# A change to a kernel

A Trainium2 kernel in raw Bass. Each change is traced through the code before it is run; then its result is given, and at the end why.

## The inputs

From the reference program:

~~~python
kernel_name = 'mk_seq_preln_d1_jaxref_r8_61f6dc'
_drawn_inputs = setup_inputs
def setup_inputs(seed: int=0):
    np.random.seed(seed)
    _w = jnp.asarray
    def _L0_attn_setup():
        import jax, jax.numpy as jnp
        import numpy as np
        N_HEADS = 16
        HEAD_DIM = 64
        ROPE_THETA = 10000.0
        EPS = 1e-06
        def _rmsnorm(x, w):
            rms = jnp.sqrt(jnp.mean(jnp.square(x), axis=-1, keepdims=True) + EPS)
            return x / rms * w
        def _rope(x, cos, sin):
            x1, x2 = jnp.split(x, 2, axis=-1)
            return jnp.concatenate([x1 * cos - x2 * sin, x1 * sin + x2 * cos], axis=-1)
        key = jax.random.key(seed)
        ks = jax.random.split(key, 3)
        B, T, C = (2, 256, 128)
        x = jax.random.normal(ks[0], (B, T, C), dtype=jnp.float32)
        wqkv = jax.random.normal(ks[1], (3 * N_HEADS * HEAD_DIM, C), dtype=jnp.float32) * C ** (-0.5)
        wo = jax.random.normal(ks[2], (C, N_HEADS * HEAD_DIM), dtype=jnp.float32) * (N_HEADS * HEAD_DIM) ** (-0.5)
        q_norm_w = jnp.ones((HEAD_DIM,), dtype=jnp.float32)
        k_norm_w = jnp.ones((HEAD_DIM,), dtype=jnp.float32)
        return {'x': x, 'wqkv': wqkv, 'wo': wo, 'q_norm_w': q_norm_w, 'k_norm_w': k_norm_w}
    _L0_attn_in = _L0_attn_setup()
    def _L0_ffn_setup():
        import math
        import jax, jax.numpy as jnp
        import numpy as np
        NUM_EXPERTS = 16
        TOP_K = 2
        CAPACITY_FACTOR = 1.25
        key = jax.random.key(seed)
        k1, k2, k3, k4 = jax.random.split(key, 4)
        d, dff, E = (128, 512, NUM_EXPERTS)
        x = jax.random.normal(k1, (4, 256, d), dtype=jnp.float32)
        router_w = jax.random.normal(k2, (E, d), dtype=jnp.float32) * d ** (-0.5)
        router_b = jnp.zeros((E,), dtype=jnp.float32)
        w1 = jax.random.normal(k3, (E, d, dff), dtype=jnp.float32) * 0.02
        b1 = jnp.zeros((E, dff), dtype=jnp.float32)
        w2 = jax.random.normal(k4, (E, dff, d), dtype=jnp.float32) * 0.02
        b2 = jnp.zeros((E, d), dtype=jnp.float32)
        return {'x': x, 'router_w': router_w, 'router_b': router_b, 'w1': w1, 'b1': b1, 'w2': w2, 'b2': b2}
    _L0_ffn_in = _L0_ffn_setup()
    _d = {'L0_attn_x': _L0_attn_in['x'], 'L0_attn_wqkv': _L0_attn_in['wqkv'], 'L0_attn_wo': _L0_attn_in['wo'], 'L0_attn_q_norm_w': _L0_attn_in['q_norm_w'], 'L0_attn_k_norm_w': _L0_attn_in['k_norm_w'], 'L0_ffn_router_w': _L0_ffn_in['router_w'], 'L0_ffn_router_b': _L0_ffn_in['router_b'], 'L0_ffn_w1': _L0_ffn_in['w1'], 'L0_ffn_b1': _L0_ffn_in['b1'], 'L0_ffn_w2': _L0_ffn_in['w2'], 'L0_ffn_b2': _L0_ffn_in['b2']}
    _x0 = _d['L0_attn_x']
    _d['L0_attn_x'] = jax.random.normal(jax.random.fold_in(jax.random.key(seed), 1), (8, 512, 128), dtype=_x0.dtype)
    del _x0
    return _d
def setup_inputs(seed=0):
    import zlib
    import numpy as np
    out = dict(_drawn_inputs(seed))
    spreads = {'L0_attn_q_norm_w': (1.0, 0.2),
     'L0_attn_k_norm_w': (1.0, 0.2),
     'L0_ffn_router_b': (0.0, 0.294),
     'L0_ffn_b1': (0.0, 0.455),
     'L0_ffn_b2': (0.0, 0.1)}
    factors = {}
    for name, (base, spread) in spreads.items():
        noise = np.random.default_rng([zlib.crc32(name.encode()), seed]).standard_normal(out[name].shape)
        drawn = base * np.exp(spread * noise) if base else spread * noise
        out[name] = jnp.asarray(drawn.astype(out[name].dtype))
    for name, factor in factors.items():
        out[name] = (out[name] * factor).astype(out[name].dtype)
    return out
~~~

## The kernel

This version passes the check below. Parts that the changes do not touch are left out, as marked.

~~~python
import concourse.bass as bass
from concourse import mybir
from contextlib import ExitStack
F32 = mybir.dt.float32
BF16 = mybir.dt.bfloat16
U32 = mybir.dt.uint32
ALU = mybir.AluOpType
ACT = mybir.ActivationFunctionType
AX = mybir.AxisListType
P = 128
B, T, C = 8, 512, 128
H, D = 16, 64
TPB = T // P
NT = B * TPB
# ... lines 15 to 18 left out
E, F, TOPK = 16, 512, 2
FC = F // P
CAP = -(-5 * B * T * TOPK // (4 * E))
# ... lines 22 to 27 stand in the diff
CHAIN = 15
PROB_OFF = [P * q * (q + 1) // 2 for q in range(TPB)]
PROB_COLS = P * TPB * (TPB + 1) // 2
PLAIN, NORM, PROJECT_OUT, NORM2, ROUTE, SCATTER = "plain", "norm", "project_out", "norm2", "route", "scatter"
class Step:
    def __init__(self, number, phase, extra=PLAIN, batch=0):
        self.number, self.phase, self.extra, self.batch = number, phase, extra, batch
# ... lines 35 to 37 left out
    def slot(self, offset):
# ... lines 39 to 43 left out
        for k, extra in enumerate((NORM, PLAIN, PLAIN, PLAIN, PROJECT_OUT, NORM2, ROUTE, SCATTER)):
# ... lines 45 to 47 left out
def has_unit(step, offset):
    return not isinstance(step.number, int) or 0 <= step.number + offset < UNITS
# ... lines 50 to 55 left out
def settle(eng, s_mark):
    eng.sem_inc(s_mark, 1)
def wait(eng, sem, value):
    if isinstance(value, int) and value <= 0:
# ... lines 60 to 68 stand in the diff
        def sb(name, shape, dt=F32):
            return ctx.enter_context(nc.sbuf_tensor(name, shape, dt))
        def psum(name, shape, dt=F32):
            return inner.enter_context(nc.psum_tensor(name, shape, dt))
        def sem(name):
            return ctx.enter_context(nc.semaphore(name))
        inner = ctx.enter_context(ExitStack())
        def sba(name, shape, dt=F32):
            return inner.enter_context(nc.sbuf_tensor(name, shape, dt))
        x = sb("x", [P, NT, C])
        routed = sb("routed", [P, 6, NT])
        ident = sb("ident", [P, P])
# ... lines 81 to 96 left out
        rot = sba("rot", [P, TPB, 2 * P])
        swp = sba("swp", [P, TPB, 2 * P])
# ... lines 99 to 104 left out
        probT = sba("probT", [P, 2, TPB, T])
        invT = sba("invT", [P, T])
        outT = sba("outT", [P, NP, T])
        yT = sba("yT", [P, T])
# ... lines 109 to 115 stand in the diff
        half = sba("half", [P, 1])
        stats = sba("stats", [P, TPB, 6])
        mv = sba("mv", [P, TPB, 2])
# ... lines 119 to 125 stand in the diff
        cand = sba("cand", [P, TPB, E])
        pick = sba("pick", [P, TOPK, TPB, E])
# ... lines 128 to 132 left out
        slot = sba("slot", [P, TOPK, TPB])
# ... lines 134 to 138 left out
        bank_m = psum("bank_m", [P, 512])
# ... lines 140 to 142 left out
        s_x = sem("s_x")
        s_const = sem("s_const")
        s_mark = sem("s_mark")
# ... lines 146 to 164 left out
        s_cos = sem("s_cos")
        s_sin = sem("s_sin")
        s_rope = sem("s_rope")
# ... lines 168 to 187 left out
        s_counted = sem("s_counted")
        s_at = sem("s_at")
# ... lines 190 to 197 stand in the diff
            return t[:, :, :].rearrange("p t (a h d) -> p (t a) h d", a=2, h=2)
        def table(t):
# ... lines 200 to 202 left out
        with nc.Block() as block:
            @block.sync
            def _(sp):
                sp.dma_start(x[:, 0:TPB, :], x_tiles[:, 0, :, :]).then_inc(s_x, 16)
                sp.dma_start(wqkv[:, :, :], wqkv_in).then_inc(s_wqkv, 16)
                for dst, src in ((normw[:, 0, :], qw_in.rearrange("(a d) -> a d", a=1).to_broadcast([P, D])),
                                 (normw[:, 1, :], kw_in.rearrange("(a d) -> a d", a=1).to_broadcast([P, D])),
                                 (cost[:, :, :], cos_in), (sint[:, :, :], sin_in)):
                    sp.dma_start(dst, src).then_inc(s_tables, 16)
                for dst, src in ((wo[:, :, :], wo_in), (rw[:, :], rw_in),
                                 (rb[:, :], rb_in.rearrange("(a n) -> a n", a=1).to_broadcast([P, E]))):
                    sp.dma_start(dst, src).then_inc(s_load, 16)
                with sp.Fori(1, B) as b:
                    sp.wait_ge(s_x, b * 16)
# ... lines 217 to 226 stand in the diff
                g.memset(ident[:, :], 0.0)
                g.memset(identb[:, :], 0.0)
# ... lines 229 to 236 left out
                for m in (ident, identb):
                    g.affine_select(out=m[:, :], in_=m[:, :], compare_op=ALU.not_equal, fill=1.0, base=0,
                                    pattern=[[-1, P]], channel_multiplier=1)
                g.affine_select(out=causal[:, :], in_=causal[:, :], compare_op=ALU.is_ge, fill=MASKED, base=0,
                                pattern=[[-1, P]], channel_multiplier=1)
                g.affine_select(out=before[:, :], in_=before[:, :], compare_op=ALU.is_gt, fill=0.0, base=0,
                                pattern=[[1, P]], channel_multiplier=-1).then_inc(s_const, 1)
                pool.wait_ge(s_const, 2)
                def ln_rstd(count):
                    pool.wait_ge(s_mv, count + 1)
                    g.tensor_tensor(out=lnv[:, :], in0=mv[:, :, 1], in1=eps[:, 1:2].to_broadcast([P, TPB]),
                                    op=ALU.add).then_inc(s_lnv, 1)
                    pool.wait_ge(s_lnv, count + 1)
                    g.tensor_tensor(out=lnr[:, :], in0=lnv[:, :], in1=half[:, 0:1].to_broadcast([P, TPB]),
                                    op=ALU.pow).then_inc(s_lnr, 1)
                def scatter(b):
                    pool.wait_ge(s_at, b + 1)
                    for i in range(TPB):
# ... lines 255 to 279 stand in the diff
                        g.tensor_tensor(out=ssv[:, :], in0=ss[:, :], in1=eps[:, 0:1].to_broadcast([P, 16]),
                                        op=ALU.add).then_inc(s_ssv, 1)
# ... lines 282 to 285 left out
                        src, dst, tab = by_head(sc), by_head(swp), table(sinw)
# ... lines 287 to 290 left out
                        last.then_inc(s_sin, 1)
                    if step.extra == SCATTER:
                        pool.wait_ge(s_scat, b * (16 * TPB * TOPK) + 16 * TPB * TOPK)
                        pool.sem_inc(s_sent, 1)
# ... lines 295 to 297 left out
            def _(dve):
                v = nc.vector
                chain = [0]
                def ln_stats(count, b):
                    for i in range(TPB):
                        last = v.bn_stats(stats[:, i, :], row(b, i))
                    last.then_inc(s_bn, 1)
                    dve.wait_ge(s_bn, count + 1)
                    settle(dve, s_mark)
                    for i in range(TPB):
                        last = v.bn_aggr(mv[:, i, :], stats[:, i, :])
                    last.then_inc(s_mv, 1)
# ... lines 310 to 325 stand in the diff
                    v.scalar_tensor_tensor(out=cosw[:, :, a, :], in0=cost[:, :, :], scalar=scale,
                                           in1=normw[:, a, None, :].to_broadcast([P, TPB, D]), op0=ALU.mult, op1=ALU.mult)
# ... lines 328 to 333 left out
                def project_out(b):
                    dve.wait_ge(s_yt, b + 1)
                    v.tensor_tensor(out=tiles_of(x, b), in0=tiles_of(x, b),
                                    in1=bank_m[:, :].rearrange("p (t c) -> p t c", c=C), op=ALU.add).then_inc(s_x2, 1)
                def add_router_bias(b):
                    dve.wait_ge(s_load, 16 * 3)
                    dve.wait_ge(s_router, b + 1)
                    v.tensor_tensor(out=logits[:, :, :], in0=bank_m[:, 0:TPB * E].rearrange("p (t e) -> p t e", e=E),
                                    in1=rb[:, None, :].to_broadcast([P, TPB, E]), op=ALU.add).then_inc(s_logits, 1)
                def then(b, ins):
                    chain[0] += 1
                    ins.then_inc(s_r, 1)
                    dve.wait_ge(s_r, b * CHAIN + chain[0])
                def over_experts(t):
                    return t[:, :, None].to_broadcast([P, TPB, E])
                def choose(b, k):
# ... lines 350 to 362 left out
                    else:
                        v.tensor_tensor(out=either[:, :, :], in0=pick[:, 0, :, :], in1=pick[:, 1, :, :],
                                        op=ALU.add).then_inc(s_either, 1)
                def count_places(b):
                    dve.wait_ge(s_counts, b + 1)
                    then(b, v.tensor_tensor(out=pos[:, :, :], in0=bank_m[:, 0:TPB * E].rearrange("p (t e) -> p t e", e=E),
                                            in1=taken[:, None, :].to_broadcast([P, TPB, E]), op=ALU.add))
                    v.tensor_tensor(out=taken[:, :], in0=bank_m[:, TPB * E:(TPB + 1) * E], in1=taken[:, :],
# ... lines 371 to 376 stand in the diff
                    v.scalar_tensor_tensor(out=slot[:, :, :], in0=choice[:, 2:4, :], scalar=float(CAP),
                                           in1=choice[:, 4:6, :], op0=ALU.mult, op1=ALU.add)
                    then(b, v.tensor_scalar(over[:, :, :], choice[:, 4:6, :], float(CAP), float(2 * SLOTS),
                                            ALU.is_ge, ALU.mult))
                    v.scalar_tensor_tensor(out=scatter_at[:, :, :], in0=slot[:, :, :], scalar=float(SLOTS),
                                           in1=over[:, :, :], op0=ALU.add, op1=ALU.add).then_inc(s_at, 1)
                    v.tensor_copy(routed[:, :, b * TPB:(b + 1) * TPB] if isinstance(b, int) else
                                  routed[:, :, bass.ds(b * TPB, TPB)], choice[:, :, :]).then_inc(s_routed, 1)
                    assert chain[0] == CHAIN
                for step in attention_steps(dve):
                    n, b = step.number, step.batch
                    for q in range(4):
# ... lines 389 to 392 left out
                        if q == 1 and has_unit(step, -1):
                            wait(dve, s_exp, n * 4)
# ... lines 395 to 406 stand in the diff
                        if (q - LAG) % 4 in (1, 2) and has_tile(step, q, LAG):
                            r = (q - LAG) % 4
                            wait(dve, s_pt, n * 4 + (q - LAG + 1))
# ... lines 410 to 415 stand in the diff
                            v.tensor_tensor(out=outT[:, step.pair(-1), :], in0=bank_o[:, :], in1=invT[:, :], op=ALU.mult).then_inc(s_outT, 1)
                        if q == 3 and has_unit(step, 2):
                            wait(dve, s_rstd, n + 3)
                            wait(dve, s_sin, n + 2)
                            v.tensor_tensor(
                                out=qk_heads(sc), in0=raw[:, step.slot(2), :, 0:2 * P].rearrange("p t (a d) -> p t a d", d=D),
# ... lines 422 to 457 stand in the diff
                count_places(B - 1)
                place_tokens(B - 1)
            @block.scalar
            def _(act):
                a = nc.scalar
                def normed_out(count):
                    act.wait_ge(s_lnT, count + 1)
                    a.activation(xnT[:, :], bank_m[:, :], ACT.Copy).then_inc(s_xnT, 1)
# ... lines 466 to 469 left out
                def normed_x2(b):
                    act.wait_ge(s_lnT, 2 * B if isinstance(b, int) else b * 2 + 3)
                    a.activation(xn2T[:, :, :], bank_m[:, :].rearrange("p (t k) -> p t k", k=P), ACT.Copy).then_inc(s_xn2T, 1)
                for step in attention_steps(act):
                    n, par, b = step.number, step.parity, step.batch
                    up = (par + 1) % 2
                    def exp_tile(q):
                        if has_unit(step, 0):
                            wait(act, s_negm, n * 4 + (q + 1))
                            for h in range(2):
                                last = a.activation(prob_tile(h, q), bank_s[:, q % 2, h, 0:(q + 1) * P], ACT.Exp,
                                                    bias=negm[:, q, h:h + 1], accum_out=psums[:, par, q, h:h + 1])
                            last.then_inc(s_exp, 1)
                    def projected(i):
                        if has_unit(step, 2):
                            wait(act, s_proj, n * 4 + (i + 9))
                            a.activation(raw[:, step.slot(2), i, :], bank_m[:, 0:QKV], ACT.Copy).then_inc(s_raw, 1)
                    def qk_out(w):
                        if has_unit(step, 1):
                            wait(act, s_qkTp, n * 2 + (3 + w))
                            a.activation(qkT[:, up, w, :], bank_m[:, :], ACT.Copy).then_inc(s_qkT, 1)
# ... lines 491 to 500 left out
                    if step.extra == PROJECT_OUT:
                        attention_projected(b)
                    if has_unit(step, 2):
# ... lines 504 to 514 stand in the diff
                            wait(act, s_inv, n)
                        a.activation(probT[:, :, 0, 0:P], bank_t[:, :, 0:P], ACT.Copy).then_inc(s_probA, 1)
                    if has_unit(step, -1):
# ... lines 518 to 524 stand in the diff
                normed_x2(B - 1)
            @block.tensor
            def _(pe):
                t = nc.tensor
                pe.sem_inc(s_pv, 1)
                pe.wait_ge(s_const, 2)
# ... lines 531 to 537 stand in the diff
                    for p in pairs:
                        last = t.matmul(bank_o[:, :], wo[:, p, :], outT[:, p, :], start=(p == 0), stop=(p == NP - 1),
                                        skip_group_check=True)
                    return last
# ... lines 542 to 556 left out
                def router(b):
                    pe.wait_ge(s_xn2T, b + 1)
                    for i in range(TPB):
                        last = t.matmul(bank_m[:, i * E:(i + 1) * E], xn2T[:, i, :], rw[:, :], start=True, stop=True)
                    last.then_inc(s_router, 1)
                for step in attention_steps(pe):
                    n, par, b = step.number, step.parity, step.batch
                    up = (par + 1) % 2
                    def scores(q):
                        if not has_unit(step, 0):
                            return
                        if q == 0:
                            wait(pe, s_qkT, n * 2 + 2)
                        wait(pe, s_exp, n * 4 + (q - 1))
                        keys = (q + 1) * P
                        for h in range(2):
                            t.matmul(bank_s[:, q % 2, h, 0:keys], qkT[D * h:D * h + D, par, 0, q * P:keys],
                                     qkT[D * h:D * h + D, par, 1, 0:keys], start=True, stop=False, skip_group_check=True)
                        for h in range(2):
                            last = t.matmul(bank_s[:, q % 2, h, q * P:keys], identb[:, :], causal[:, :],
                                            start=False, stop=True, skip_group_check=True)
                        last.then_inc(s_scores, 1)
# ... lines 579 to 612 left out
                    def values():
                        if not has_unit(step, -1):
                            return
                        wait(pe, s_rinvw, n)
                        wait(pe, s_probA, n * 2)
                        wait(pe, s_probT, n * 2)
                        if step.extra == PROJECT_OUT:
                            wait(pe, s_yT, b + 1)
                        for j in range(TPB):
                            for h in range(2):
                                last = t.matmul(bank_o[D * h:D * h + D, j * P:T], raw[:, step.slot(-1), j, 2 * P + D * h:2 * P + D * h + D],
                                                probT[:, h, j, j * P:T], start=(j == 0), stop=(j == TPB - 1),
                                                skip_group_check=True)
                        last.then_inc(s_pv, 1)
                    def inverse_sums():
                        if not has_unit(step, -1):
                            return
                        for i in range(TPB):
                            last = t.transpose(bank_t[:, i // 2, (i % 2 + 1) * P:(i % 2 + 2) * P],
                                               rinvw[:, i, :, :].rearrange("p h d -> p (h d)"), ident[:, :])
                        last.then_inc(s_inv, 1)
                    def qk_transposed(w):
# ... lines 635 to 638 left out
                        else:
                            wait(pe, s_rope, n + 2)
# ... lines 641 to 666 left out
                    if step.extra == PROJECT_OUT:
                        project_out(range(NP // 2, NP)).then_inc(s_y, 1)
                    project(3)
                    scores(2)
                    if step.extra in (NORM, PROJECT_OUT, NORM2, ROUTE):
                        wait(pe, s_raw, n * 4 + 12)
                        if step.extra == NORM:
                            normed(b * 2 - 1, xn)
# ... lines 675 to 713 stand in the diff
        def psum(name, shape, dt=F32):
            return ctx.enter_context(nc.psum_tensor(name, shape, dt))
        def sem(name):
            return ctx.enter_context(nc.semaphore(name))
# ... lines 718 to 731 stand in the diff
        hT = sb("hT", [P, 2, FC, CAP])
        ye = sb("ye", [P, 2, SJ, C])
        rows = [sb(f"rows{k}", [P, 2, TPB, C]) for k in range(TOPK)]
        res = sb("res", [P, 2, TPB, C])
        bank_x = psum("bank_x", [P, 2, 512])
        bank_h = psum("bank_h", [P, 2, 2, 512])
        bank_y = psum("bank_y", [P, 2, 512])
        s_load = sem("s_load2")
# ... lines 740 to 746 stand in the diff
        s_xTp = sem("s_xTp")
        s_xT = sem("s_xT")
# ... lines 749 to 751 left out
        s_ye = sem("s_ye")
        s_store = [sem("s_store0"), sem("s_store1")]
        s_rows = [sem("s_rows0"), sem("s_rows1")]
        s_mid = sem("s_mid")
        s_res = sem("s_res")
        s_out = [sem("s_out0"), sem("s_out1")]
        with nc.Block() as block:
            @block.sync
            def _(sp):
                for dst, src in ((b1[:, :], b1_in),
                                 (b2[:, :, :].rearrange("p e c -> p (e c)"),
                                  b2_in.rearrange("(a e) c -> a (e c)", a=1).to_broadcast([P, E * C]))):
                    sp.dma_start(dst, src).then_inc(s_load, 16)
                def load_slots(e, par):
                    src = packed_view[:, e] if isinstance(e, int) else \
                        packed_view[:, bass.ds(e, 1)].rearrange("p e j c -> p (e j) c")
                    sp.dma_start(xe[:, par, :, :], src).then_inc(s_xe[par], 16)
                def load_w1(e, par):
                    src = w1_in[e] if isinstance(e, int) else w1_in[bass.ds(e, 1)].rearrange("e p f -> p (e f)")
                    sp.dma_start(w1[:, par, :], src).then_inc(s_w1[par], 16)
                def load_w2(e, par):
# ... lines 773 to 784 stand in the diff
                sp.wait_ge(s_scat, 16 * TOPK * NT)
                for e in range(2):
                    load_slots(e, e)
# ... lines 788 to 826 stand in the diff
                steps = [0]
                dve.sem_inc(s_ye, 1)
                def then(ins):
# ... lines 830 to 837 stand in the diff
                dve.wait_ge(s_load, 32)
# ... lines 839 to 851 stand in the diff
                for k in range(TOPK):
                    then(v.tensor_tensor(out=tmp[k][:, :], in0=gate[k][:, :], in1=kept[k][:, :], op=ALU.mult))
                then(v.tensor_tensor(out=denom[:, :], in0=tmp[0][:, :], in1=tmp[1][:, :], op=ALU.add))
                then(v.tensor_scalar(denom[:, :], denom[:, :], 1e-9, None, ALU.add))
                then(v.reciprocal(gap[:, :], denom[:, :]))
                for k in range(TOPK):
# ... lines 858 to 864 stand in the diff
                                        in0=bank_y[:, part, 0:n * C].rearrange("p (j c) -> p j c", c=C),
                                        in1=bias[:, None, :].to_broadcast([P, n, C]), op=ALU.add).then_inc(s_ye, 1)
# ... lines 867 to 873 left out
                        add_bias(k * 2 + par, par)
                for par in range(2):
                    add_bias(E - 2 + par, par)
                def combine(k, par):
                    dve.wait_ge(s_rows[par], k * (16 * TPB * TOPK) + 16 * TPB * TOPK)
                    wait(dve, s_out[par], k * 16)
                    def column(t, i):
                        n = k * (2 * TPB) + (par * TPB + i)
                        return t[:, n:n + 1] if isinstance(n, int) else t[:, bass.ds(n, 1)]
# ... lines 883 to 892 left out
                    last.then_inc(s_res, 1)
# ... lines 894 to 899 left out
            def _(act):
# ... lines 901 to 904 left out
                with act.Fori(0, E // 2) as k:
                    for par in range(2):
                        e = k * 2 + par
                        for c in range(FC):
                            for hf in range(2):
                                act.wait_ge(s_hp, e * 8 + (2 * c + hf + 1))
                                settle(act, s_mark)
                                a.activation(hT[:, par, c, hf * HALF:(hf + 1) * HALF], bank_h[:, c % 2, hf, 0:HALF],
                                             ACT.Gelu, bias=b1[:, bass.ds(e * FC + c, 1)]).then_inc(s_h, 1)
            @block.tensor
            def _(pe):
                t = nc.tensor
                def slots_in(e, par):
# ... lines 918 to 924 stand in the diff
                    pe.wait_ge(s_w1[par], e * 8 + (16 - 8 * par))
# ... lines 926 to 930 left out
                def outputs(e, par):
                    pe.wait_ge(s_h, e * 8 + 8)
                    pe.wait_ge(s_w2[par], e * 8 + (16 - 8 * par))
                    wait(pe, s_ye, e * 2 + 1)
# ... lines 935 to 986 left out
~~~

## The check

Each version is built for the chip and then run in the instruction-level simulator with its race detector on. The run must end, and the outputs must be finite and agree with the reference within bounds. A version can fail by a data race, a semaphore race, a deadlock, NaN or inf, wrong values, a read of memory that it has not written, or a refusal by the build. The simulator fills memory that was never written with NaN and refuses most reads of bytes that still belong to an earlier tile. The race detector takes semaphore waits and drains, with what follows from them, as order. Queue order serves between TensorE's matmuls and transposes, except in the row-tile case below; on another engine it does not order a compute instruction's write after an earlier compute instruction's read, whatever the distance. It also counts as data races, when nothing orders them, two engines on one PSUM bank and 32-partition quadrant, reads included; two matmuls from different row tiles of one tiling mode into one bank and quadrant; and two Pool instructions in which different Q7 cores both read or both write the same 16 partitions, the cores being counted from each operand's start partition. A wait on an engine's compute instruction covers its earlier compute instructions. Most reads of SBUF or PSUM bytes last written under another tensor's name are refused, padding included.

## Change 1, to the kernel above

~~~diff
--- before.py
+++ after.py
@@ -22,6 +22,9 @@
 SJ = CAP // P
 HALF = CAP // 2
 SLOTS = E * CAP
+TOKENS = B * T
+ROW = C + 1
+NOWHERE = 2.0 ** 16
 RMS_EPS, LN_EPS = 1e-6, 1e-5
 MASKED = -1e30
 LAG = 2
@@ -60,9 +63,10 @@
         return
     eng.wait_ge(sem, value)
 def build(nc, x_in, wqkv_in, wo_in, qw_in, kw_in, rw_in, rb_in, w1_in, b1_in, w2_in, b2_in, cos_in, sin_in, out):
-    packed = nc.dram_tensor("packed", (SLOTS, C), F32, kind="Internal").ap()
-    expert_out = nc.dram_tensor("expert_out", (SLOTS, C), F32, kind="Internal").ap()
-    fill_rows = 2 * CAP
+    packed = nc.dram_tensor("packed", (SLOTS, ROW), F32, kind="Internal").ap()
+    results = nc.dram_tensor("results", (TOPK * TOKENS, C), F32, kind="Internal").ap()
+    fill_rows = 8 * P
+    fills = (SLOTS + TOPK * TOKENS) // fill_rows
     x_tiles = x_in.rearrange("b (t p) c -> p b t c", p=P)
     out_tiles = out.rearrange("b (t p) c -> p b t c", p=P)
     with ExitStack() as ctx:
@@ -109,7 +113,7 @@
         rw = sba("rw", [P, E])
         rb = sba("rb", [P, E])
         eps = sba("eps", [P, 2])
-        zeros = sba("zeros", [P, fill_rows * C // P])
+        empty = sba("empty", [P, fill_rows // P, ROW])
         xn2T = sba("xn2T", [P, TPB, P])
         before = sba("before", [P, P], BF16)
         onesb = sba("onesb", [P, P], BF16)
@@ -119,7 +123,7 @@
         lnv = sba("lnv", [P, TPB])
         lnr = sba("lnr", [P, TPB])
         xn = sba("xn", [P, TPB, C])
-        xn2 = sba("xn2", [P, TPB, C])
+        xn2 = sba("xn2", [P, TOPK, TPB, ROW])
         logits = sba("logits", [P, TPB, E])
         iota = sba("iota", [P, TPB, E])
         is_max = sba("is_max", [P, TPB, E])
@@ -190,8 +194,9 @@
         s_scat = sem("s_scat")
         s_routed = sem("s_routed")
         s_sent = sem("s_sent")
-        s_zero = sem("s_zero")
+        s_empty = sem("s_empty")
         s_fill = sem("s_fill")
+        s_goal = sem("s_goal")
         def qk_heads(t):
             return t[:, :, :].rearrange("p t (a d) -> p t a d", d=D)
         def by_head(t):
@@ -217,10 +222,13 @@
                     settle(sp, s_mark)
                     sp.dma_start(x[:, bass.ds(b * TPB, TPB), :],
                                  x_tiles[:, bass.ds(b, 1), :, :].rearrange("p b t c -> p (b t) c")).then_inc(s_x, 16)
-                sp.wait_ge(s_zero, 1)
+                sp.wait_ge(s_empty, 2)
                 for i in range(SLOTS // fill_rows):
-                    sp.dma_start(packed[i * fill_rows:(i + 1) * fill_rows, :].rearrange("(p r) c -> p (r c)", p=P),
-                                 zeros[:, :]).then_inc(s_fill, 16)
+                    sp.dma_start(packed[i * fill_rows:(i + 1) * fill_rows, :].rearrange("(p r) c -> p r c", p=P),
+                                 empty[:, :, :]).then_inc(s_fill, 16)
+                for i in range(TOPK * TOKENS // fill_rows):
+                    sp.dma_start(results[i * fill_rows:(i + 1) * fill_rows, :].rearrange("(p r) c -> p r c", p=P),
+                                 empty[:, :, 0:C]).then_inc(s_fill, 16)
             @block.gpsimd
             def _(pool):
                 g = nc.gpsimd
@@ -255,25 +263,28 @@
                         for k in range(TOPK):
                             g.indirect_dma_start(
                                 out=packed, out_offset=bass.IndirectOffsetOnAxis(ap=scatter_at[:, k, i:i + 1], axis=0),
-                                in_=xn2[:, i, :], in_offset=None, bounds_check=SLOTS - 1,
+                                in_=xn2[:, k, i, :], in_offset=None, bounds_check=SLOTS - 1,
                                 oob_is_err=False).then_inc(s_scat, 16)
                 ln_rstd(0)
-                g.memset(zeros[:, :], 0.0).then_inc(s_zero, 1)
+                g.memset(empty[:, :, 0:C], 0.0).then_inc(s_empty, 1)
+                g.memset(empty[:, :, C:ROW], NOWHERE).then_inc(s_empty, 1)
+                g.iota(xn2[:, :, :, C:ROW], pattern=[[TOKENS, TOPK], [P, TPB], [0, 1]], base=-T, channel_multiplier=1,
+                       allow_small_or_imprecise_dtypes=True)
                 g.iota(iota[:, :, :], pattern=[[0, TPB], [1, E]], base=-E, channel_multiplier=0,
                        allow_small_or_imprecise_dtypes=True).then_inc(s_const, 1)
                 pool.sem_inc(s_sent, 1)
                 for step in attention_steps(pool):
                     n, b = step.number, step.batch
-                    if has_unit(step, 1):
+                    if step.extra == NORM:
+                        ln_rstd(b * 2 - 1)
+                    if has_unit(step, 1) and step.extra != SCATTER:
                         wait(pool, s_sin, n + 2)
                         wait(pool, s_cos, n + 2)
                         g.tensor_tensor(out=rot[:, :, :], in0=rot[:, :, :], in1=swp[:, :, :], op=ALU.add).then_inc(s_rope, 1)
-                    if step.extra == NORM:
-                        ln_rstd(b * 2 - 1)
                     if step.extra == NORM2:
                         ln_rstd(b * 2 + 2)
                     if step.extra == SCATTER:
-                        pool.wait_ge(s_fill, 16 * (SLOTS // fill_rows))
+                        pool.wait_ge(s_fill, 16 * fills)
                         scatter(b)
                     if has_unit(step, 2):
                         wait(pool, s_ss, n + 3)
@@ -310,16 +321,21 @@
                 def ln_apply(count, b, to):
                     dve.wait_ge(s_lnr, count + 1)
                     for i in range(TPB):
-                        last = v.tensor_scalar(to[:, i, :], row(b, i), mv[:, i, 0:1], lnr[:, i:i + 1],
-                                               ALU.subtract, ALU.mult)
+                        for t in to:
+                            last = v.tensor_scalar(t[:, i, 0:C], row(b, i), mv[:, i, 0:1], lnr[:, i:i + 1],
+                                                   ALU.subtract, ALU.mult)
                     last.then_inc(s_lnx, 1)
+                def ln2_apply(b):
+                    dve.wait_ge(s_sent, b + 1)
+                    ln_apply(b * 2 + 2 if not isinstance(b, int) else 2 * B - 1, b, [xn2[:, k] for k in range(TOPK)])
+                    v.tensor_scalar(xn2[:, :, :, C:ROW], xn2[:, :, :, C:ROW], float(T), None, ALU.add).then_inc(s_goal, 1)
                 def row(b, i):
                     if isinstance(b, int):
                         return x[:, b * TPB + i, :]
                     return x[:, bass.ds(b * TPB + i, 1), :].rearrange("p a c -> p (a c)")
                 dve.wait_ge(s_x, 16)
                 ln_stats(0, 0)
-                ln_apply(0, 0, xn)
+                ln_apply(0, 0, [xn])
                 dve.wait_ge(s_tables, 16 * 4)
                 for a in range(2):
                     scale = D ** -0.5 if a == 0 else 1.0
@@ -371,6 +387,7 @@
                                     op=ALU.add).then_inc(s_counted, 1)
                 def place_tokens(b):
                     dve.wait_ge(s_counted, b + 1)
+                    dve.wait_ge(s_goal, b + 1)
                     then(b, v.tensor_tensor(out=place[:, :, :, :], in0=pick[:, :, :, :],
                                             in1=pos[:, None, :, :].to_broadcast([P, TOPK, TPB, E]), op=ALU.mult))
                     then(b, v.tensor_reduce(out=choice[:, 4:6, :], in_=place[:, :, :, :], axis=AX.X, op=ALU.add))
@@ -395,12 +412,24 @@
                             v.reciprocal(rinv[:, :, :], psums[:, 1 - step.parity, :, :]).then_inc(s_rinv, 1)
                             wait(dve, s_rinv, n)
                             v.tensor_copy(rinvw[:, :, :, :], rinv[:, :, :, None].to_broadcast([P, TPB, 2, D])).then_inc(s_rinvw, 1)
+                        if q == 0 and step.extra == NORM:
+                            dve.wait_ge(s_x, b * 16 + 16)
+                            settle(dve, s_mark)
+                            ln_stats(b * 2 - 1, b)
                         if q == 0 and has_unit(step, 1):
                             wait(dve, s_sc, n + 2)
                             wait(dve, s_qkTp, n * 2 + 2)
                             v.tensor_tensor(out=by_head(rot), in0=by_head(sc),
                                             in1=table(cosw)[:, :, None, :].to_broadcast([P, 8, 2, D]),
                                             op=ALU.mult).then_inc(s_cos, 1)
+                        if q == 1 and step.extra == SCATTER:
+                            dve.wait_ge(s_cos, n + 2)
+                            dve.wait_ge(s_sin, n + 2)
+                            v.tensor_tensor(out=rot[:, :, :], in0=rot[:, :, :], in1=swp[:, :, :], op=ALU.add).then_inc(s_rope, 1)
+                        if q == 2 and step.extra == PROJECT_OUT:
+                            project_out(b)
+                        if q == 2 and step.extra == ROUTE:
+                            count_places(b)
                         if q == 2 and has_unit(step, 2):
                             wait(dve, s_sq, n + 3)
                             v.tensor_reduce(out=ss[:, :], in_=qk_heads(sq), axis=AX.X, op=ALU.add).then_inc(s_ss, 1)
@@ -410,6 +439,8 @@
                             v.tensor_copy(
                                 probT[:, :, 0:r + 1, r * P:(r + 1) * P],
                                 bank_t[:, :, 0:(r + 1) * P].rearrange("p h (j k) -> p h j k", k=P)).then_inc(s_probT, 1)
+                        if q == 2 and step.extra == NORM2:
+                            add_router_bias(b)
                         if q == 2 and has_unit(step, -1):
                             wait(dve, s_invT, n)
                             wait(dve, s_pv, n + 1)
@@ -422,36 +453,24 @@
                                 in1=rstd[:, :].rearrange("p (t a) -> p t a", a=4)[:, :, :, None].to_broadcast([P, TPB, 4, D]),
                                 op=ALU.mult).then_inc(s_sc, 1)
                         if step.extra == NORM:
-                            if q == 0:
-                                dve.wait_ge(s_x, b * 16 + 16)
-                                settle(dve, s_mark)
-                                ln_stats(b * 2 - 1, b)
                             if q == 1:
-                                ln_apply(b * 2 - 1, b, xn)
-                        if step.extra == PROJECT_OUT and q == 2:
-                            project_out(b)
+                                ln_apply(b * 2 - 1, b, [xn])
                         if step.extra == NORM2:
                             if q == 0:
                                 dve.wait_ge(s_x2, b + 1)
                                 settle(dve, s_mark)
                                 ln_stats(b * 2 + 2, b)
                             if q == 1:
-                                dve.wait_ge(s_sent, b + 1)
-                                ln_apply(b * 2 + 2, b, xn2)
-                            if q == 2:
-                                add_router_bias(b)
+                                ln2_apply(b)
                         if step.extra == ROUTE:
                             if q < 2:
                                 choose(b, q)
-                            if q == 2:
-                                count_places(b)
                             if q == 3:
                                 place_tokens(b)
                 project_out(B - 1)
                 dve.wait_ge(s_x2, B)
                 ln_stats(2 * B - 1, B - 1)
-                dve.wait_ge(s_sent, B)
-                ln_apply(2 * B - 1, B - 1, xn2)
+                ln2_apply(B - 1)
                 add_router_bias(B - 1)
                 for k in range(TOPK):
                     choose(B - 1, k)
@@ -504,11 +523,15 @@
                         wait(act, s_ss, n + 2)
                         wait(act, s_raw, n * 4 + 12)
                         a.activation(sq[:, :, :], raw[:, step.slot(2), :, 0:2 * P], ACT.Square, scale=D ** -0.5).then_inc(s_sq, 1)
-                    exp_tile(2)
                     if step.extra == NORM:
                         normed_out(b * 2 - 1)
                     if step.extra == NORM2:
                         normed_x2(b)
+                    if step.extra in (PLAIN, SCATTER):
+                        qk_out(0)
+                    exp_tile(2)
+                    if step.extra in (NORM, PROJECT_OUT, ROUTE):
+                        qk_out(0)
                     if has_tile(step, 2, LAG):
                         wait(act, s_pt, n * 4 + 1)
                         if has_unit(step, -1):
@@ -518,7 +541,8 @@
                         wait(act, s_inv, n)
                         a.activation(invT[:, :].rearrange("p (a k) -> p a k", a=2), bank_t[:, :, P:3 * P],
                                      ACT.Copy).then_inc(s_invT, 1)
-                    qk_out(0)
+                    if step.extra == NORM2:
+                        qk_out(0)
                     qk_out(1)
                     exp_tile(3)
                 attention_projected(B - 1)
@@ -531,7 +555,7 @@
                 def normed(count, xn):
                     pe.wait_ge(s_lnx, count + 1)
                     for i in range(TPB):
-                        last = t.transpose(bank_m[:, i * P:(i + 1) * P], xn[:, i, :], ident[:, :])
+                        last = t.transpose(bank_m[:, i * P:(i + 1) * P], xn[:, i, 0:C], ident[:, :])
                     last.then_inc(s_lnT, 1)
                 normed(0, xn)
                 def project_out(pairs):
@@ -675,39 +699,47 @@
                         if step.extra == PROJECT_OUT:
                             projected_back(b)
                         if step.extra == NORM2:
-                            normed(b * 2 + 2, xn2)
+                            normed(b * 2 + 2, xn2[:, 0])
                         if step.extra == ROUTE:
                             counts(b)
-                    values()
-                    transposed(2)
-                    inverse_sums()
-                    if step.extra == NORM2:
-                        router(b)
                     if step.extra in (PLAIN, SCATTER):
                         qk_transposed(0)
-                    scores(3)
-                    if step.extra in (PLAIN, SCATTER):
+                        values()
+                        transposed(2)
+                        inverse_sums()
+                        scores(3)
                         qk_transposed(1)
-                        transposed(3)
+                    elif step.extra == NORM2:
+                        values()
+                        router(b)
+                        transposed(2)
+                        inverse_sums()
+                        qk_transposed(0)
+                        scores(3)
+                        qk_transposed(1)
                     else:
+                        values()
                         qk_transposed(0)
-                        transposed(3)
+                        transposed(2)
+                        inverse_sums()
+                        scores(3)
                         qk_transposed(1)
+                    transposed(3)
                 pe.wait_ge(s_outT, UNITS)
                 pe.wait_ge(s_yT, B - 1)
                 project_out(range(NP)).then_inc(s_y, 1)
                 projected_back(B - 1)
-                normed(2 * B - 1, xn2)
+                normed(2 * B - 1, xn2[:, 0])
                 router(B - 1)
                 pe.wait_ge(s_logits, B)
                 counts(B - 1)
         inner.close()
-        experts(nc, x, routed, ident, s_mark, s_scat, s_routed, out_tiles, packed, expert_out, w1_in, b1_in, w2_in, b2_in)
-def experts(nc, x, routed, ident, s_mark, s_scat, s_routed, out_tiles, packed, expert_out,
+        experts(nc, x, routed, ident, s_mark, s_scat, s_routed, out_tiles, packed, results, w1_in, b1_in, w2_in, b2_in)
+def experts(nc, x, routed, ident, s_mark, s_scat, s_routed, out_tiles, packed, results,
             w1_in, b1_in, w2_in, b2_in):
     w2_view = w2_in.rearrange("e (c p) n -> p e c n", p=P)
     packed_view = packed.rearrange("(e j p) c -> p e j c", e=E, p=P)
-    expert_view = expert_out.rearrange("(e j p) c -> p e j c", e=E, p=P)
+    results_view = results.rearrange("(k b t p) c -> p k b t c", k=TOPK, b=B, p=P)
     with ExitStack() as ctx:
         def sb(name, shape, dt=F32):
             return ctx.enter_context(nc.sbuf_tensor(name, shape, dt))
@@ -718,14 +750,14 @@
         b1 = sb("b1", [P, E * FC])
         b2 = sb("b2", [P, E, C])
         kept = [sb(f"kept{k}", [P, NT]) for k in range(TOPK)]
-        slot = [sb(f"slot{k}", [P, NT]) for k in range(TOPK)]
         gate = [sb(f"gate{k}", [P, NT]) for k in range(TOPK)]
         tmp = [sb(f"tmp{k}", [P, NT]) for k in range(TOPK)]
-        gather_at = [sb(f"gather_at{k}", [P, NT], U32) for k in range(TOPK)]
+        goals = sb("goals", [P, E, SJ], U32)
+        goal = sb("goal", [P, 2, SJ], U32)
         gap = sb("gap", [P, NT])
         egap = sb("egap", [P, NT])
         denom = sb("denom", [P, NT])
-        xe = sb("xe", [P, 2, SJ, C])
+        xe = sb("xe", [P, 2, SJ, ROW])
         w1 = sb("w1", [P, 2, F])
         w2 = sb("w2", [P, 2, FC, C])
         xeT = sb("xeT", [P, 2, CAP])
@@ -740,7 +772,7 @@
         s_g = sem("s_g")
         s_gap = sem("s_gap")
         s_egap = sem("s_egap")
-        s_at = sem("s_at2")
+        s_goals = sem("s_goals")
         s_xe = [sem("s_xe0"), sem("s_xe1")]
         s_w1 = [sem("s_w1_0"), sem("s_w1_1")]
         s_w2 = [sem("s_w2_0"), sem("s_w2_1")]
@@ -773,12 +805,6 @@
                     src = w2_view[:, e] if isinstance(e, int) else \
                         w2_view[:, bass.ds(e, 1)].rearrange("p e c n -> p (e c) n")
                     sp.dma_start(w2[:, par, :, :], src).then_inc(s_w2[par], 16)
-                def store_expert(e, par):
-                    sp.wait_ge(s_ye, e * 2 + 3)
-                    settle(sp, s_mark)
-                    dst = expert_view[:, e] if isinstance(e, int) else \
-                        expert_view[:, bass.ds(e, 1)].rearrange("p e j c -> p (e j) c")
-                    sp.dma_start(dst, ye[:, par, :, :]).then_inc(s_store[par], 16)
                 for e in range(2):
                     load_w1(e, e)
                     load_w2(e, e)
@@ -788,39 +814,50 @@
                 with sp.Fori(0, E // 2 - 1) as k:
                     for par in range(2):
                         e = k * 2 + par
-                        sp.wait_ge(s_xTp, e + 1)
+                        sp.wait_ge(s_xT, e + 1)
                         settle(sp, s_mark)
                         load_slots(e + 2, par)
                         sp.wait_ge(s_hp, e * 8 + 8)
                         settle(sp, s_mark)
                         load_w1(e + 2, par)
-                        store_expert(e, par)
+                        sp.wait_ge(s_ye, e * 2 + 3)
+                        settle(sp, s_mark)
                         load_w2(e + 2, par)
+                def load_rows(b, par):
+                    for k in range(TOPK):
+                        src = results_view[:, k, b] if isinstance(b, int) else \
+                            results_view[:, k, bass.ds(b, 1)].rearrange("p b t c -> p (b t) c")
+                        sp.dma_start(rows[k][:, par, :, :], src).then_inc(s_rows[par], 16)
                 for par in range(2):
-                    store_expert(E - 2 + par, par)
-                with sp.Fori(0, B // 2) as k:
+                    sp.wait_ge(s_store[par], 16 * SJ * (E // 2))
+                for par in range(2):
+                    load_rows(par, par)
+                with sp.Fori(0, B // 2 - 1) as k:
                     for par in range(2):
                         sp.wait_ge(s_res, k * 2 + (par + 1))
                         settle(sp, s_mark)
                         sp.dma_start(out_tiles[:, bass.ds(k * 2 + par, 1)].rearrange("p b t c -> p (b t) c"),
                                      res[:, par, :, :]).then_inc(s_out[par], 16)
+                        sp.wait_ge(s_res, k * 2 + (par + 1))
+                        settle(sp, s_mark)
+                        load_rows(k * 2 + (par + 2), par)
+                for par in range(2):
+                    sp.wait_ge(s_res, B - 1 + par)
+                    sp.dma_start(out_tiles[:, B - 2 + par], res[:, par, :, :]).then_inc(s_out[par], 16)
                 for par in range(2):
                     sp.wait_ge(s_out[par], 16 * (B // 2))
             @block.gpsimd
             def _(pool):
                 g = nc.gpsimd
-                pool.wait_ge(s_at, 1)
-                for par in range(2):
-                    pool.wait_ge(s_store[par], 16 * (E // 2))
-                for b in range(B):
-                    if b >= 2:
-                        pool.wait_ge(s_res, b - 1)
-                    for i in range(TPB):
-                        for k in range(TOPK):
-                            at = gather_at[k][:, b * TPB + i:b * TPB + i + 1]
-                            g.indirect_dma_start(out=rows[k][:, b % 2, i, :], out_offset=None, in_=expert_out,
-                                                 in_offset=bass.IndirectOffsetOnAxis(ap=at, axis=0),
-                                                 bounds_check=SLOTS - 1, oob_is_err=False).then_inc(s_rows[b % 2], 16)
+                def scatter(e, par):
+                    pool.wait_ge(s_ye, e * 2 + 3)
+                    for j in range(SJ):
+                        g.indirect_dma_start(out=results, out_offset=bass.IndirectOffsetOnAxis(ap=goal[:, par, j:j + 1], axis=0),
+                                             in_=ye[:, par, j, :], in_offset=None, bounds_check=TOPK * TOKENS - 1,
+                                             oob_is_err=False).then_inc(s_store[par], 16)
+                with pool.Fori(0, E // 2) as k:
+                    for par in range(2):
+                        scatter(k * 2 + par, par)
             @block.vector
             def _(dve):
                 v = nc.vector
@@ -830,8 +867,11 @@
                     steps[0] += 1
                     ins.then_inc(s_g, 1)
                     dve.wait_ge(s_g, steps[0])
+                def of_expert(t, e):
+                    return t[:, e, :] if isinstance(e, int) else t[:, bass.ds(e, 1), :].rearrange("p a c -> p (a c)")
                 def slots_out(e, par):
                     dve.wait_ge(s_xTp, e + 1)
+                    v.tensor_copy(of_expert(goals, e), xe[:, par, :, C:ROW].rearrange("p j a -> p (j a)")).then_inc(s_goals, 1)
                     v.tensor_copy(xeT[:, par, 0:512], bank_x[:, 0, :])
                     v.tensor_copy(xeT[:, par, 512:CAP], bank_x[:, 1, 0:CAP - 512]).then_inc(s_xT, 1)
                 slots_out(0, 0)
@@ -839,13 +879,9 @@
                 dve.wait_ge(s_routed, B)
                 v.tensor_tensor(out=gap[:, :], in0=routed[:, 1, :], in1=routed[:, 0, :], op=ALU.subtract).then_inc(s_gap, 1)
                 for k in range(TOPK):
-                    v.tensor_scalar(kept[k][:, :], routed[:, 4 + k, :], float(CAP), None, ALU.is_lt)
-                    then(v.tensor_scalar(slot[k][:, :], routed[:, 2 + k, :], float(CAP), float(SLOTS), ALU.mult, ALU.add))
-                    then(v.tensor_tensor(out=slot[k][:, :], in0=slot[k][:, :], in1=routed[:, 4 + k, :], op=ALU.add))
-                    last = v.tensor_scalar(gather_at[k][:, :], slot[k][:, :], float(SLOTS - 1), None, ALU.min)
-                last.then_inc(s_at, 1)
+                    last = v.tensor_scalar(kept[k][:, :], routed[:, 4 + k, :], float(CAP), None, ALU.is_lt)
+                then(last)
                 dve.wait_ge(s_egap, 1)
-                dve.wait_ge(s_at, 1)
                 then(v.tensor_scalar(denom[:, :], egap[:, :], 1.0, None, ALU.add))
                 then(v.reciprocal(gate[0][:, :], denom[:, :]))
                 then(v.tensor_tensor(out=gate[1][:, :], in0=gate[0][:, :], in1=egap[:, :], op=ALU.mult))
@@ -858,7 +894,9 @@
                     then(v.tensor_tensor(out=gate[k][:, :], in0=tmp[k][:, :], in1=gap[:, :], op=ALU.mult))
                 def add_bias(e, par):
                     bias = b2[:, e, :] if isinstance(e, int) else b2[:, bass.ds(e, 1), :].rearrange("p a c -> p (a c)")
-                    wait(dve, s_store[par], e * 8 - 8 * par)
+                    wait(dve, s_store[par], e * (8 * SJ) - 8 * SJ * par)
+                    dve.wait_ge(s_goals, e + 1)
+                    v.tensor_copy(goal[:, par, :], of_expert(goals, e))
                     for part, (lo, n) in enumerate(((0, 4), (4, 1))):
                         dve.wait_ge(s_yp, e * 2 + (part + 1))
                         v.tensor_tensor(out=ye[:, par, lo:lo + n, :],
@@ -918,7 +956,7 @@
                     pe.wait_ge(s_xe[par], e * 8 + (16 - 8 * par))
                     wait(pe, s_xT, e)
                     for j in range(SJ):
-                        last = t.transpose(bank_x[:, j // 4, (j % 4) * P:(j % 4 + 1) * P], xe[:, par, j, :], ident[:, :])
+                        last = t.transpose(bank_x[:, j // 4, (j % 4) * P:(j % 4 + 1) * P], xe[:, par, j, 0:C], ident[:, :])
                     last.then_inc(s_xTp, 1)
                 def hidden(e, par):
                     pe.wait_ge(s_xT, e + 1)
~~~

### Trace

1. The hunks in order.
 - Constants: TOKENS = 4096, ROW = 129, NOWHERE = 65536. CAP = 640, SJ = 5, SLOTS = 10240.
 - DRAM: `packed` gets 129 columns, `results` (8192, 128) replaces `expert_out`, `fills` = 18.
 - SBUF: `empty` replaces `zeros`; `xn2` becomes [P, 2, 4, 129].
 - Semaphores: `s_empty`, `s_goal`.
 - SP: fills of `packed` and `results`.
 - Pool: memsets, a goal iota, `ln_rstd` moved up for NORM, the rope add skipped in SCATTER.
 - DVE: `ln2_apply`, a wait on `s_goal`, the rope add in SCATTER, and extras moved within q.
 - ACT and PE: `qk_out(0)` and `qk_transposed(0)` moved.
 - Experts: `goals`, `goal`, wider `xe`, `s_goals`; SP no longer stores experts, it loads `rows` from `results`; Pool scatters `ye`; DVE copies goals and waits on `s_store` by 80.

2. Fills. `SLOTS // fill_rows` = 10 and 8192 // 1024 = 8, together 18, so `s_fill` ends at 288 = 16 * 18. SP waits for both memsets. Source [P, 8, 129] or [P, 8, 128] matches (p r) c with r = 8. Every row of both DRAM tensors is written before Pool passes 288 and scatters.

3. Goal column. The iota gives 4096k + 128i + p - 512, and each `ln2_apply` adds 512, so batch 0 holds token numbers 0 to 511 and batch 7 ends at 4095 for k = 0. Does anything order DVE's first read after the Pool iota? `ln_apply` first waits `s_lnr`, which a later Pool instruction increments, and a wait covers the earlier ones. Its rewrite against the scatter's read of batch b - 1 is held by `s_sent`, incremented after the full `s_scat`. `place_tokens` waits `s_goal` b + 1, so `s_at` covers the column for the scatter.

4. Memory taken over at `inner.close()`. The last scatter reads `xn2`, and SP loads `b1`, `b2`, `w1`, `w2` ahead of its own wait on `s_scat`. By the printed declarations these end near element 5828 past the common base, while `rot`, `swp`, `probT`, `invT` and `outT` alone put 10752 elements before `xn2`. No overlap under stack allocation. Growth of inner SBUF is 4128 - 5120 + 4128 - 2048 = 1088 bytes, small.

5. Rope add on DVE in SCATTER. `s_rope` now has two incrementing engines. Can their increments change places? DVE waits `s_sin` n + 2, which Pool raises in step n - 1 after its rope add of that step. In step n + 1 Pool waits `s_cos` n + 3, which DVE raises after its add. The sequence stays n + 1, n + 2, n + 3. Pool's next write of `swp` reads `sc`, made at DVE q == 3, after the add at q == 1; Pool's wait on `s_sc` lies in lines left out, so that edge is not confirmed in print.

6. Moved transposes. In PLAIN, PE does `scores(2)`, `qk_transposed(0)`, `values()`; ACT does `qk_out(0)` before `exp_tile(2)`. `qk_transposed(0)` needs the rope, from DVE q0 and Pool (DVE q1 in SCATTER), neither of which needs `exp_tile(2)`. In ROUTE the transpose now precedes `transposed(2)`, and DVE's `count_places` now precedes the `s_invT` wait, so no circle forms there. In PROJECT_OUT the same holds for `project_out`. In NORM2 `router(b)` follows `values()` and precedes `inverse_sums()`, while DVE waits `s_router` before `s_invT`: consistent. The bank_m guards inside `qk_transposed` are left out.

7. NORM on Pool. `ln_rstd(b * 2 - 1)` now precedes the rope add. DVE's `ln_stats` precedes its cos product at q == 0 and needs only `s_x` and its own `s_bn`. Pool gets `s_mv`, then `s_cos`. Closed.

8. Expert input. `slots_out` copies `xe[:, par, :, C:ROW]` after `s_xTp`, which follows PE's wait on the load. SP now waits `s_xT` e + 1 before overwriting `xe`, and that increment comes after the goal copy. Merging j with a trailing size-one dimension is a view of stride 129; whether the builder accepts it, the Trainium skill does not say. U32 output from values up to 65536 is exact in the fp32 datapath, as the Trainium skill's VectorE page states exactness below 2^24.

9. Expert output. For e = 2k + par the DVE wait is 40e - 40par, which is 80k: k = 0 gives 0, k = 3 gives 240, k = 7 gives 560. Each Pool scatter adds 5 * 16 = 80, so these match. `goal` is rewritten only after that wait. Pool waits `s_ye` 2e + 3: one initial, two per expert, correct. SP waits 16 * 5 * 8 = 640 on both parities before reading `results`. Unfilled slots carry 65536 and exceed bound 8191, so they are skipped.

10. `rows` loads. `load_rows(b, par)` issues one DMA per k: `sp.dma_start(rows[k][:, par, :, :], src).then_inc(s_rows[par], 16)`, hence 2 * 16 = 32 per batch. The removed Pool gathers issued TPB * TOPK = 8 DMAs per batch, hence 128. Was the consumer changed? `combine` lies between the last DVE hunk and the PE hunk and is printed unchanged: `dve.wait_ge(s_rows[par], k * (16 * TPB * TOPK) + 16 * TPB * TOPK)`. At k = 0 it needs 128.

11. Running this by hand. Before its output loop SP issues `load_rows(0, 0)` and `load_rows(1, 1)`: `s_rows[0]` = 32, `s_rows[1]` = 32. SP then waits `s_res` >= 1 at k = 0, par = 0, before any further load. `s_res` is raised only at the end of `combine`. `combine(0, 0)` waits for 128 and has 32. Could another increment help? Pool's gathers are gone and Pool only raises `s_store`; the left-out lines of `combine` are past its wait. Even all four loads per parity would reach 128 only at the last batch, while the last trip k = 3 asks for 512. SP and DVE hold each other for ever.

12. Weighing. The riskiest ordering changes, `swp` and `s_rope` across engines, hold as far as printed. The trailing-dimension rearrange and the hidden bank_m guards remain small risks of an earlier failure. The `s_rows` count is short by a factor of four on every schedule, so the expected end is a stop in the combine stage, with DVE on `s_rows[0]` and SP on `s_res`.

Verdict before the run: it deadlocks (chance of passing: 2 in 100).

### Result

The version deadlocked.

~~~text
DeadlockException: Deadlock detected!
simulate(): machine quiescent with 17 timeline(s) still parked — deadlock:
  core 0 I-3772: parked on SemWait { wait: SyncWait { sync_type: semaphore, id: 178, ant_name: Some("s_res"), wait_mode: sem_ge_reg, wait_value: None, wait_reg: Some("SP_tmp_3769") }, receive_overhead_ns: 0 }
  core 0 I-4040: parked on SemWait { wait: SyncWait { sync_type: semaphore, id: 175, ant_name: Some("s_rows0"), wait_mode: sem_ge_imm, wait_value: Some(128), wait_reg: None }, receive_overhead_ns: 7 }
  core 0 I-4624: parked on SemWait { wait: SyncWait { sync_type: semaphore, id: 97, ant_name: Some("barrier_Pool_Activation_PE_DVE_SP_release"), wait_mode: sem_ge_imm, wait_value: Some(1), wait_reg: None }, receive_overhead_ns: 4 }
[cut]
~~~

## Trying a fix

Steps 10 and 11 found this. The message's `s_rows0` at 128 is the wait in `combine`; `s_res`, compared with register `SP_tmp_3769`, is SP's output wait. The barrier line follows, and the rest is cut. The wait must count 32 per batch.

~~~diff
--- before.py
+++ after.py
@@ -914,5 +914,5 @@
                     add_bias(E - 2 + par, par)
                 def combine(k, par):
-                    dve.wait_ge(s_rows[par], k * (16 * TPB * TOPK) + 16 * TPB * TOPK)
+                    dve.wait_ge(s_rows[par], k * (16 * TOPK) + 16 * TOPK)
                     wait(dve, s_out[par], k * 16)
                     def column(t, i):
~~~

Each parity now needs 32, 64, 96 and 128, which its four `load_rows` calls supply. SP reloads a parity only after `s_res` from the `combine` that used it, so no later increment can fill an earlier count. The `s_scat` counts keep TPB because that scatter still issues eight DMAs per batch. The combine stage has not yet run, so a race or wrong values there could still appear; that risk looks small. Chance of passing: 85 in 100.

The patched version passed the check.

The passing run confirms that `combine` now gets the counts it asks for, and no race or wrong value showed behind the deadlock; it is a simulator run, and the patched version was not run on a chip. The patch cures the fault: it mends the stale count and takes no wait away. It gives up no overlap and no part of the change, and the printed code shows no other wait on `s_rows`.

## Why change 1 failed

The deciding rule is in the code: a wait must not exceed the increments that can precede it. Before the change the eight gathers per batch matched the factor `TPB * TOPK`, so the wait was exact. The Trainium skill's page on debugging hangs lists unsatisfiable semaphore waits as a cause, so a chip would hang too (not run).

The trace in hindsight. The forecast before the first run was right, and steps 10 and 11 decided it. Recounted, 18 fills, 288, 80 per expert and 640 per parity all hold. Step 4 rests on an assumed stack allocation and on `NP`, whose definition is left out. Steps 5 and 6 rest on left-out waits for `swp` and bank_m. The builder's acceptance of the rearrange in step 8 is settled, since the program was built and ran to the deadlock. The patched version, which keeps those orders, shows no race there in the simulator.

To carry over. When a change alters how many DMAs raise a semaphore, recount the increments per round and compare them with every wait on that semaphore, including waits in code that the diff leaves untouched.
